# A change to a kernel

A Trainium2 kernel in raw Bass. Each change is traced through the code before it is run; then its result is given, and at the end why.

## The inputs

From the reference program:

~~~python
kernel_name = 'mk_adj_preln_d4_adj_r2_574c8e'
~~~

The reference program's inputs, by name, type and shape:

~~~text
x: float32 [4096, 128]
adj: float32 [4096, 4096]
L0_gnn_W: float32 [128, 128]
L0_gnn_a: float32 [64]
L1_gnn_W_self: float32 [128, 128]
L1_gnn_W_neigh: float32 [128, 128]
L2_gnn_W_msg: float32 [128, 128]
L2_gnn_b_msg: float32 [128]
L2_gnn_W_ih: float32 [384, 128]
L2_gnn_W_hh: float32 [384, 128]
L2_gnn_b_ih: float32 [384]
L2_gnn_b_hh: float32 [384]
L3_gnn_embed: float32 [128, 128]
L3_gnn_layer: float32 [256, 128]
L3_gnn_embed_bias: float32 [128]
L3_gnn_layer_bias: float32 [128]
~~~

## The kernel

This version passes the check below. Parts that the changes do not touch are left out, as marked.

~~~python
import concourse.bass as bass
from concourse import mybir
from contextlib import ExitStack
P = 128
N = 4096
D = 128
NT = N // P
TG = 4
NG = NT // TG
GW = TG * P
HEADS = 4
HD = D // HEADS
SPLIT = 1024.0
EPS_LN = 1e-5
EPS_BALL = 1e-7
MAX_TANH = 1.0 - 1e-6
SERIES_BELOW = 0.25
WIDE_SPREAD = 8.0
PIECE_T = NT // 2
PIECE = PIECE_T * P
NPIECE = 2 * NT
NBUF = 3
DVE_PART = PIECE // 2
ONE_FP8 = float(0x38)
PIECES_STATS, PIECES_PROJ, PIECES_SPLIT, PIECES_MAIN = 1, 1, 1, 5
PIECES_WEIGHTS = 2
FIRST_SPLIT = NG * (PIECES_STATS + PIECES_PROJ) + PIECES_WEIGHTS
FIRST_MAIN = FIRST_SPLIT + NG * PIECES_SPLIT
HI = D + HEADS + 1
LO = D + HEADS
OPW = HI + LO
CHUNKS = N // GW
TURNS_START, TURNS_ROWS, TURNS_MASK, TURNS_LOGITS, TURNS_OUT, TURNS_OPERAND = 3, 11, 3, 3, 4, 7
TURNS_HEAD = 4 + TURNS_LOGITS * CHUNKS + 5 + TURNS_OUT * CHUNKS + 1
TURNS_TILE = TURNS_MASK * CHUNKS + HEADS * TURNS_HEAD
TURN_ROWS = TURNS_START
TURN_ATTEND = TURN_ROWS + TURNS_ROWS * NT
TURN_OPERAND = TURN_ATTEND + TURNS_TILE * NT
TURN_END = TURN_OPERAND + TURNS_OPERAND * NT
MASKED = 1e9
M_SELF, M_NEIGH, M_MSG, M_HR, M_HZ, M_HN, M_EMB, M_TOP, M_BOT = range(9)
NM = 9
M_IH = NM
N_RAW = (NM + 3) * D
R_EMB, R_LAY = 0, D
R_COL = 2 * D
N_ROWS = R_COL + 8
W_TOP = 4096.0
def build_graph_stack(nc, x_rows, adj_pieces, proj, consts0, matrices, vectors, p1_rows, out_rows):
    fp32, fp16, u8, u32 = mybir.dt.float32, mybir.dt.float16, mybir.dt.uint8, mybir.dt.uint32
    fp8 = mybir.dt.float8e4
    ALU = mybir.AluOpType
    ACT = mybir.ActivationFunctionType
    AX = mybir.AxisListType
    import math
    SCALE = 1.0 / math.sqrt(HD)
    with ExitStack() as ctx:
        def sb(name, shape, dt):
            return ctx.enter_context(nc.sbuf_tensor(name, shape, dt))
        def sem(name):
            return ctx.enter_context(nc.semaphore(name))
# ... lines 62 to 65 left out
        region_st = sb("region_st", [P, NBUF * PIECE], fp32)
# ... lines 67 to 90 left out
        def take_words(n):
            at[0] += n
            return region_st[:, at[0] - n:at[0]]
# ... lines 94 to 98 left out
        def work():
            return take_words(GW)
# ... lines 101 to 115 left out
        def col4(i):
            return scr[:, 4 * i:4 * i + 4]
        def tiles(v):
            return v.rearrange("p (t d) -> p t d", d=D)
        def tile(v, t):
            return v[:, t * D:(t + 1) * D]
# ... lines 122 to 125 left out
        Z_ONLY, H_ONLY, BOTH = (0, 1), (1, 2), (0, 2)
        def pair(i, part):
            return scr[:, 4 * (i + part[0]):4 * (i + part[1])]
# ... lines 129 to 152 left out
        acc = ctx.enter_context(nc.psum_tensor("acc", [P, 8, GW], fp32))
# ... lines 154 to 156 left out
        S = {n: sem(n) for n in (
# ... lines 158 to 162 left out
            "top_ready", "topall_ready", "w16_ready", "odd_ready", "odd_sum", "flag_ready", "turn", "gen_in",
            "pre_tr", "pre_hT", "agg_full", "aThi_ready", "aT_ready", "l1_self", "l1_neigh",
            "msg_full", "msg_ready", "gates_full", "rz_ready", "t_ready", "n_ready", "u_ready", "uT_full",
            "relu_ready", "row16hi_ready", "row16_ready", "ssh_ready", "x3_ready", "h3_tr", "h3T_ready", "emb_full", "top_full", "p1_ready", "p1_out", "p1_in",
            "nrmh_ready", "nrme_ready", "nrmz_ready", "sqe_ready", "sqz_ready", "ln_in", "ln_out", "th_in", "th_out", "tha_in", "tha_out",
            "z_ready", "coef_ready", "zs_ready", "bhi_ready", "norms_full", "ssa_ready", "ssc_ready", "p2_full", "v_ready",
            "x4_ready", "out_done")}
        landing = [sem(f"landing{b}") for b in range(NBUF)]
        block = ctx.enter_context(nc.Block())
        def tile_of(g, t):
            return bass.ds(g * TG + t, 1)
        def group_of(g):
            return bass.ds(g * TG, TG)
        class Steps:
            def __init__(self, eng, s):
                self.eng, self.s, self.base, self.g, self.per, self.k = eng, s, 0, 0, 0, 0
            def loop(self, g, per):
                self.g, self.per, self.k = g, per, 0
            def end(self, trips):
                assert self.k == self.per, (self.k, self.per)
                self.base += trips * self.per
                self.g, self.per, self.k = 0, 0, 0
            def step(self, ins):
                ins.then_inc(self.s, 1)
                self.k += 1
                if not self.per:
                    self.base, self.k = self.base + 1, 0
            def settle(self):
                self.eng.wait_ge(self.s, self.base + self.g * self.per + self.k)
            def link(self, ins):
                self.step(ins)
                self.settle()
        @block.sync
        def _(sp):
# ... lines 197 to 203 left out
            def relay_and_refill(r, n_of, b):
                nxt = (b + 1) % NBUF
                sp.wait_ge(landing[nxt], 16 * r + (32 if nxt == 0 else 16))
                sp.sem_inc(S["landed"], 1)
                sp.wait_ge(S["conv_v"], n_of + 1)
                sp.wait_ge(S["conv_s"], n_of + 1)
                sp.dma_start(stage[:, b, :], adj_pieces[bass.ds(n_of + NBUF, 1)].rearrange("a p n -> p (a n)")
                             if not isinstance(n_of, int) else adj_pieces[n_of + NBUF]).then_inc(landing[b], 16)
            rounds = (NPIECE - NBUF) // NBUF
            with sp.Fori(0, rounds) as r:
# ... lines 214 to 245 left out
            def fetch_p1(g):
                buf = p1_in[:, bass.ds(g % 2 * GW, GW)] if not isinstance(g, int) else p1_in[:, g % 2 * GW:(g % 2 + 1) * GW]
                sp.dma_start(tiles(buf), p1_rows[:, group_of(g), :]).then_inc(S["p1_in"], 16)
            def store(g):
                sp.wait_ge(S["x4_ready"], g + 1)
                sp.dma_start(out_rows[:, group_of(g), :], x[:, group_of(g), :]).then_inc(S["out_done"], 16)
# ... lines 252 to 262 left out
        def _(dve):
            v = nc.vector
            me = Steps(dve, S["dve_step"])
            def copy(dst, src):
                return v.tensor_scalar(dst, src, 1.0, None, ALU.mult)
            def convert(n):
                dve.wait_ge(S["landed"], n + 1)
                adj_flat = adj[:].rearrange("p i j n -> p (i j n)")
                src = region_st[:, bass.ds((n % NBUF) * PIECE, DVE_PART)]
                v.tensor_scalar(adj_flat[:, bass.ds(n * PIECE, DVE_PART)], src, ONE_FP8, None, ALU.mult).then_inc(S["conv_v"], 1)
            def anchor():
                v.memset(small[:, 50:51], 0.0)
            def statistics(g):
                anchor()
                for t in range(TG):
                    me.step(v.bn_stats(st[:, t, :], x[:, tile_of(g, t), :].rearrange("p a d -> p (a d)")))
                me.settle()
                anchor()
                for t in range(TG):
                    me.step(v.bn_aggr(mv[:, t, :], st[:, t, :]))
                me.settle()
                me.step(copy(mean[:, group_of(g)].rearrange("p (t a) -> p t a", a=1), mv[:, :, 0:1]))
                v.tensor_scalar(rs[:, group_of(g)].rearrange("p (t a) -> p t a", a=1), mv[:, :, 1:2], EPS_LN,
                                1.0 / SPLIT ** 2, ALU.add, ALU.mult).then_inc(S["ve_ready"], 1)
            def normalised(g, dst, steps=True):
                for t in range(TG):
                    last = v.tensor_scalar(dst(t), x[:, tile_of(g, t), :].rearrange("p a d -> p (a d)"),
                                           mean[:, tile_of(g, t)],
                                           rs[:, tile_of(g, t)], ALU.subtract, ALU.mult)
                    if steps and t < TG - 1:
                        me.step(last)
                return last
# ... lines 295 to 307 left out
            with dve.Fori(0, NG) as g:
                me.loop(g, 2 * TG + 1)
                statistics(g)
                convert(g)
            me.end(NG)
            dve.wait_ge(S["rs_ready"], NG)
            def early_rows(g):
                normalised(g, lambda t: xn_early[:, bass.ds(g % 2, 1), t, :].rearrange("p a d -> p (a d)")
                           if not isinstance(g, int) else xn_early[:, g % 2, t, :], steps=False).then_inc(S["xn0_ready"], 1)
            early_rows(0)
            with dve.Fori(1, NG) as g:
# ... lines 319 to 350 left out
            def attend(g, n, prev):
                last = isinstance(g, int) and g == NG - 1
                for i in range(NPIECE - n if last else 3):
                    convert(n + i)
                    if i == 1 and prev is not None:
                        low_operand(prev, 0, xn, hs_a)
                dve.wait_ge(S["acc_full"], (g + 1) * TG)
                sums = acc[:, bass.ds(g % 2 * TG, TG), :] if not isinstance(g, int) else acc[:, g % 2 * TG:(g % 2 + 1) * TG, :]
                me.step(v.tensor_scalar(deg[:, group_of(g)].rearrange("p (t a) -> p t a", a=1), sums[:, :, D + HEADS:HI],
                                        1.0, None, ALU.mult))
# ... lines 361 to 365 left out
                v.tensor_tensor(xn.rearrange("p t (h d) -> p t h d", d=HD), num, rb, ALU.mult).then_inc(S["acc_read"], 1)
                if not last:
                    convert(n + 3)
                dve.wait_ge(S["acc_read"], g + 1)
                me.link(v.tensor_tensor(x[:, group_of(g), :], x[:, group_of(g), :], xn, ALU.add))
                statistics(g)
                if not last:
                    convert(n + 4)
                high_operand(g, 0, xn)
                if last:
                    low_operand(g, 0, xn, hs_a)
            def high_operand(g, count, xnew):
                dve.wait_ge(S["rs_ready"], g + NG + count + 1)
                normalised(g, lambda t: xnew[:, t, :]).then_inc(S["xnew_ready"], 1)
            def low_operand(g, count, xnew, hs):
                dve.wait_ge(S["hi_ready"], g + count + 1)
                dve.wait_ge(S["xnew_ready"], g + count + 1)
                v.scalar_tensor_tensor(hs[:, group_of(g), 1, :], xnew, 0.0, hs[:, group_of(g), 0, :],
                                       ALU.max, ALU.subtract).then_inc(S["hs_ready"], 1)
                dve.wait_ge(S["hs_ready"], g + count + 1)
            attend(0, FIRST_MAIN, None)
            with dve.Fori(1, NG - 1) as g:
                me.loop(g - 1, 4 + 2 * TG + 1 + TG - 1)
                attend(g, g * PIECES_MAIN + FIRST_MAIN, g - 1)
            me.end(NG - 2)
            attend(NG - 1, (NG - 1) * PIECES_MAIN + FIRST_MAIN, NG - 2)
            def general_attention():
                turn = S["turn"]
                def row_of(v3, i):
                    return v3[:, bass.ds(i, 1), :].rearrange("p a d -> p (a d)")
                def tile_statistics(i, at, scale):
                    dve.wait_ge(turn, at)
                    anchor()
                    v.bn_stats(gst, row_of(x, i)).then_inc(turn, 1)
                    dve.wait_ge(turn, at + 1)
                    anchor()
                    v.bn_aggr(gmv, gst).then_inc(turn, 1)
                    dve.wait_ge(turn, at + 2)
                    v.tensor_scalar(grs, gmv[:, 1:2], EPS_LN, scale, ALU.add, ALU.mult).then_inc(turn, 1)
                    dve.wait_ge(turn, at + 4)
                    v.tensor_scalar(gxn, row_of(x, i), gmv[:, 0:1], grs, ALU.subtract, ALU.mult).then_inc(turn, 1)
# ... lines 407 to 509 left out
            def low_aggregate(g, count):
                dve.wait_ge(S["aThi_ready"], g + count + 1)
                src = agg[:, bass.ds((g + count) % 2, 1), :].rearrange("p a n -> p (a n)")
                v.scalar_tensor_tensor(aT16[:, 1, :], src, 1.0 / SPLIT, aT16[:, 0, :], ALU.mult,
                                       ALU.subtract).then_inc(S["aT_ready"], 1)
            with dve.Fori(0, NG) as g:
# ... lines 516 to 527 left out
                low_operand(g, NG, tiles(dT), hs_b)
            me.end(NG)
            C = col4
            def artanh_start(part):
                nrm, (clipped, floored) = pair(NE_Z, part), (pair(CL, part), pair(NRM, part))
                me.step(v.tensor_scalar(floored, nrm, EPS_BALL, None, ALU.max))
                v.tensor_scalar(clipped, nrm, EPS_BALL, MAX_TANH, ALU.max, ALU.min).then_inc(S["ln_in"], 1)
            def artanh_series(part, count):
                clipped, square, series = pair(CL, part), pair(PP, part), pair(SER, part)
                dve.wait_ge(S["ln_in"], count)
                me.link(v.tensor_tensor(square, clipped, clipped, ALU.mult))
                me.step(v.reciprocal(pair(KAP, part), pair(NRM, part)))
                me.link(v.tensor_scalar(series, square, 1.0 / 11, None, ALU.mult))
                for k in (9, 7, 5, 3):
                    me.link(v.scalar_tensor_tensor(series, series, 1.0 / k, square, ALU.add, ALU.mult))
                me.step(v.scalar_tensor_tensor(series, series, 1.0, clipped, ALU.add, ALU.mult))
                me.step(v.tensor_scalar(pair(MASK, part), clipped, SERIES_BELOW, None, ALU.is_lt))
            def artanh_finish(part, count):
                series, at = pair(SER, part), pair(AT, part)
                dve.wait_ge(S["ln_out"], count)
                me.link(v.tensor_tensor(at, pair(LNP, part), pair(LNM, part), ALU.subtract))
                me.link(v.scalar_tensor_tensor(series, at, -0.5, series, ALU.mult, ALU.add))
                me.link(v.tensor_tensor(series, series, pair(MASK, part), ALU.mult))
                me.link(v.scalar_tensor_tensor(at, at, 0.5, series, ALU.mult, ALU.add))
                me.link(v.tensor_tensor(pair(KAP, part), at, pair(KAP, part), ALU.mult))
            def dots(e_tiles, bias, scale):
                for t in range(TG):
                    me.step(v.tensor_tensor_reduce(out=tile(dve_junk, t), in0=e_tiles(t), in1=bias, scale=scale,
                                                   scalar=0.0, op0=ALU.mult, op1=ALU.add, accum_out=C(DOT)[:, t:t + 1]))
            def exp_argument(kappa):
                me.link(v.tensor_tensor(C(N2), C(NE_E), kappa, ALU.mult))
                v.tensor_scalar(C(N2), C(N2), EPS_BALL, None, ALU.max).then_inc(S["th_in"], 1)
# ... lines 560 to 576 left out
            def ball_rows(e_tiles, bias):
                for t in range(TG):
                    me.step(v.tensor_scalar(tile(z_rows, t), e_tiles(t), C(CA)[:, t:t + 1], None, ALU.mult))
                me.settle()
                for t in range(TG):
                    last = v.scalar_tensor_tensor(tile(z_rows, t), bias, C(CB)[:, t:t + 1], tile(z_rows, t), ALU.mult, ALU.add)
                    if t < TG - 1:
                        me.step(last)
                last.then_inc(S["z_ready"], 1)
            def layer2(a, b, c):
                A, B, E = a is not None, b is not None, c is not None
# ... lines 588 to 594 left out
                if B:
                    dve.wait_ge(S["row16hi_ready"], b + 1)
                    v.scalar_tensor_tensor(row16[:, 1, :, :], tiles(dT), 0.0, row16[:, 0, :, :], ALU.max,
                                           ALU.subtract).then_inc(S["row16_ready"], 1)
                part = BOTH if B and E else H_ONLY if B else Z_ONLY
                count = b + 1 if B else NG + 1
                if E:
                    dve.wait_ge(S["nrmz_ready"], c + 1)
                if B:
                    dve.wait_ge(S["nrmh_ready"], b + 1)
                if B or E:
                    artanh_start(part)
                if B:
                    me.step(copy(ssh[:, group_of(b)], C(SSH)))
                if B or E:
                    artanh_series(part, count)
                if A:
# ... lines 612 to 620 left out
                    v.tensor_tensor(zT, zT, rT, ALU.add).then_inc(S["u_ready"], 1)
                if B or E:
                    artanh_finish(part, count)
                if E:
# ... lines 625 to 646 left out
            with dve.Fori(2, NG) as g:
                me.loop(g - 2, STEPS_2)
                layer2(g, g - 1, g - 2)
            me.end(NG - 2)
            layer2(None, NG - 1, NG - 2)
            layer2(None, None, NG - 1)
            def layer3(a, b):
                A, B = a is not None, b is not None
                def vrow(t):
                    return tile(dT, t)
                if A:
                    low_aggregate(a, 2 * NG)
                if B:
                    dve.wait_ge(S["nrmz_ready"], b + NG + 1)
                    artanh_start(Z_ONLY)
                    artanh_series(Z_ONLY, b + NG + 2)
                if A:
                    dve.wait_ge(S["norms_full"], a + 1)
                    copy(C(SSA), bank[5][:, 0:TG]).then_inc(S["ssa_ready"], 1)
                if B:
                    dots(vrow, b3l, 1.0)
                    artanh_finish(Z_ONLY, b + NG + 2)
                    dve.wait_ge(S["nrme_ready"], b + NG + 1)
                    exp_argument(pair(KAP, Z_ONLY))
                if A:
                    dve.wait_ge(S["nrmh_ready"], a + NG + 1)
                    v.tensor_scalar(C(N2A), C(NE_H), EPS_BALL, None, ALU.max).then_inc(S["tha_in"], 1)
                if B:
                    sum_coefficients(pair(KAP, Z_ONLY), b + NG + 1, y2l)
                if A:
                    dve.wait_ge(S["tha_in"], a + 1)
                    me.link(v.reciprocal(C(BETA), C(N2A)))
                    dve.wait_ge(S["tha_out"], a + 1)
                    me.link(v.tensor_tensor(C(BETA), C(BETA), C(THA), ALU.mult))
                    me.step(v.tensor_scalar(C(COEF), C(BETA), w_unscale[:, M_BOT:M_BOT + 1], None, ALU.mult))
                    me.link(v.tensor_tensor(C(SSC), C(BETA), C(BETA), ALU.mult))
                    me.link(v.tensor_tensor(C(SSC), C(SSC), C(SSA), ALU.mult))
                    v.tensor_tensor(C(SSC), C(SSC), ssh[:, group_of(a)], ALU.add).then_inc(S["ssc_ready"], 1)
                if B:
                    ball_rows(vrow, b3l)
                    dve.wait_ge(S["z_ready"], b + NG + 1)
                    v.tensor_tensor(x[:, group_of(b), :], x[:, group_of(b), :], tiles(z_rows), ALU.add).then_inc(S["x4_ready"], 1)
                if A:
                    dve.wait_ge(S["p1_in"], a * 16 + 16)
                    dve.wait_ge(S["p2_full"], a + 1)
                    for t in range(TG):
                        p1_t = p1_in[:, bass.ds(a % 2 * GW + t * D, D)] if not isinstance(a, int) else \
                            p1_in[:, a % 2 * GW + t * D:a % 2 * GW + (t + 1) * D]
                        last = v.scalar_tensor_tensor(vrow(t), tile(bank[3], t), C(COEF)[:, t:t + 1], p1_t, ALU.mult, ALU.add)
                        if t < TG - 1:
                            me.step(last)
                    last.then_inc(S["v_ready"], 1)
                    dve.wait_ge(S["v_ready"], a + 1)
                if B:
                    dve.wait_ge(S["x4_ready"], b + 1)
            layer3(0, None)
            with dve.Fori(1, NG) as g:
                me.loop(g - 1, STEPS_3)
                layer3(g, g - 1)
            me.end(NG - 1)
            layer3(None, NG - 1)
        @block.gpsimd
        def _(pool):
            q = nc.gpsimd
            def power(dst, src, half):
                return q.tensor_tensor(dst, src, half, ALU.pow)
            pool.wait_ge(S["consts_set"], 1)
            def inverse_deviation(g, count):
                pool.wait_ge(S["ve_ready"], g + count + 1)
                power(rs[:, group_of(g)], rs[:, group_of(g)], mhalf).then_inc(S["rs_ready"], 1)
            with pool.Fori(0, NG) as g:
                inverse_deviation(g, 0)
            pool.wait_ge(S["ext_ready"], 1)
            q.partition_all_reduce(extall, ext, P, bass.bass_isa.ReduceOp.max).then_inc(S["extall_ready"], 1)
            with pool.Fori(0, NG) as g:
                inverse_deviation(g, NG)
            pool.wait_ge(S["flag_ready"], 1)
            general = pool.value_load(flag, min_val=0, max_val=1)
            with pool.If(general > 0):
                for first, per in ((TURN_ROWS, TURNS_ROWS), (TURN_OPERAND, TURNS_OPERAND)):
                    with pool.Fori(0, NT) as i:
                        pool.wait_ge(S["turn"], i * per + (first + 3))
                        power(grs, grs, mhalf[:, 0:1]).then_inc(S["turn"], 1)
                pool.wait_ge(S["turn"], TURN_END + 1)
            pool.wait_ge(S["top_ready"], 1)
            q.partition_all_reduce(topall, top, P, bass.bass_isa.ReduceOp.max).then_inc(S["topall_ready"], 1)
            with pool.Fori(0, NG) as g:
                inverse_deviation(g, 2 * NG)
            def norm_h(g):
                pool.wait_ge(S["ssh_ready"], g + 1)
                power(col4(NE_H), col4(SSH), phalf).then_inc(S["nrmh_ready"], 1)
            def norm_e(g, count):
                pool.wait_ge(S["sqe_ready"], g + count + 1)
                power(col4(NE_E), col4(SSE), phalf).then_inc(S["nrme_ready"], 1)
            def norm_z(g):
                pool.wait_ge(S["sqz_ready"], g + 1)
                power(col4(NE_Z), col4(SSZ), phalf).then_inc(S["nrmz_ready"], 1)
            inverse_deviation(0, 3 * NG)
            with pool.Fori(1, NG) as g:
                norm_h(g - 1)
                norm_e(g - 1, 0)
                inverse_deviation(g, 3 * NG)
                norm_z(g - 1)
            norm_h(NG - 1)
            norm_e(NG - 1, 0)
            norm_z(NG - 1)
            def norms_3(g):
                pool.wait_ge(S["ssa_ready"], g + 1)
                power(col4(NE_H), col4(SSA), phalf).then_inc(S["nrmh_ready"], 1)
                pool.wait_ge(S["ssc_ready"], g + 1)
                power(col4(NE_Z), col4(SSC), phalf).then_inc(S["nrmz_ready"], 1)
            norms_3(0)
            with pool.Fori(1, NG) as g:
                norm_e(g - 1, NG)
                norms_3(g)
            norm_e(NG - 1, NG)
        @block.scalar
        def _(act):
            a = nc.scalar
            def convert(n):
                act.wait_ge(S["landed"], n + 1)
                adj_flat = adj[:].rearrange("p i j n -> p (i j n)")
                a.activation(adj_flat[:, bass.ds(n * PIECE + DVE_PART, PIECE - DVE_PART)],
                             region_st[:, bass.ds((n % NBUF) * PIECE + DVE_PART, PIECE - DVE_PART)], ACT.Copy,
                             scale=ONE_FP8).then_inc(S["conv_s"], 1)
            def relu_rows_T(g):
                act.wait_ge(S["tr0_full"], g + 1)
                dst = hT_early[:, bass.ds(g % 2, 1), :].rearrange("p a n -> p (a n)") if not isinstance(g, int) else hT_early[:, g % 2, :]
                a.activation(dst, bank[4], ACT.Relu, scale=1.0 / SPLIT).then_inc(S["hT0_ready"], 1)
            def projections(g):
                act.wait_ge(S["xp_full"], g + 1)
                for half in range(2):
                    b = bank[5 + half][:, 0:2 * (D + HEADS)].rearrange("p (t c) -> p t c", c=D + HEADS)
                    a.activation(xp[:, bass.ds(g * TG + 2 * half, 2), :], b[:, :, 0:D], ACT.Copy)
                    last = a.activation(w[:, bass.ds(g * TG + 2 * half, 2), :], b[:, :, D:D + HEADS], ACT.Copy)
                last.then_inc(S["xp_read"], 1)
            with act.Fori(0, NG) as g:
                convert(g)
            relu_rows_T(0)
            with act.Fori(1, NG) as g:
                convert(g + NG * PIECES_STATS - 1)
                relu_rows_T(g)
                projections(g - 1)
            projections(NG - 1)
            convert(NG * (PIECES_STATS + PIECES_PROJ) - 1)
            convert(FIRST_SPLIT - 2)
            act.wait_ge(S["shift_ready"], 1)
            for h in range(HEADS):
                wh = w[:, :, h:h + 1].rearrange("p t a -> p (t a)")
                a.activation(wh, wh, ACT.Exp, bias=shift[:, h:h + 1], scale=SCALE).then_inc(S["w_ready"], 1)
            act.wait_ge(S["w_ready"], HEADS)
            a.copy(op0[:, :, D:D + HEADS], w[:]).then_inc(S["whi_ready"], 1)
            convert(FIRST_SPLIT - 1)
            with act.Fori(0, NG) as g:
                act.wait_ge(S["y_ready"], g + 1)
                a.copy(op0[:, group_of(g), 0:D], xp[:, group_of(g), :]).then_inc(S["hi0_ready"], 1)
                convert(g + FIRST_SPLIT)
            def high_part(g, cnt, src, hs, func):
                act.wait_ge(S["xnew_ready"], g + cnt + 1)
                a.activation(hs[:, group_of(g), 0, :], src, func).then_inc(S["hi_ready"], 1)
            convert(FIRST_MAIN)
            with act.Fori(0, NG - 1) as g:
                for i in range(1, PIECES_MAIN):
                    convert(g * PIECES_MAIN + (FIRST_MAIN + i))
                convert(g * PIECES_MAIN + (FIRST_MAIN + PIECES_MAIN))
                high_part(g, 0, xn, hs_a, ACT.Relu)
            for n in range(FIRST_MAIN + (NG - 1) * PIECES_MAIN + 1, NPIECE):
                convert(n)
            high_part(NG - 1, 0, xn, hs_a, ACT.Relu)
            def own_rows_T(g, cnt):
                act.wait_ge(S["pre_tr"], g + cnt + 1)
                a.activation(hT16, tr16, ACT.Copy).then_inc(S["pre_hT"], 1)
            def high_aggregate(g, cnt, square):
                act.wait_ge(S["agg_full"], g + cnt + 1)
                src = agg[:, bass.ds((g + cnt) % 2, 1), :].rearrange("p a n -> p (a n)")
                if square:
                    a.activation(msgT, src, ACT.Square, scale=1.0 / SPLIT)
                a.activation(aT16[:, 0, :], src, ACT.Copy, scale=1.0 / SPLIT).then_inc(S["aThi_ready"], 1)
            def square_sums(src, sums, scale=1.0):
                for t in range(TG):
                    last = a.activation(tile(junk8, t), src(t), ACT.Square, scale=scale, accum_out=sums[:, t:t + 1])
                return last
            def logarithms(part, n):
                act.wait_ge(S["ln_in"], n)
                a.activation(pair(LNP, part), pair(CL, part), ACT.Ln, bias=1.0)
                a.activation(pair(LNM, part), pair(CL, part), ACT.Ln, bias=1.0, scale=-1.0).then_inc(S["ln_out"], 1)
            def tanh_of(n):
                act.wait_ge(S["th_in"], n)
                a.activation(col4(TH), col4(N2), ACT.Tanh).then_inc(S["th_out"], 1)
            act.wait_ge(S["flag_ready"], 1)
            general = act.value_load(flag, min_val=0, max_val=1)
            with act.If(general > 0):
                with act.Fori(0, NT) as i:
                    for h in range(HEADS):
                        k = CHUNKS * TURNS_MASK + h * TURNS_HEAD + 4 + CHUNKS * TURNS_LOGITS + 2
                        act.wait_ge(S["turn"], i * TURNS_TILE + (TURN_ATTEND + k))
                        a.activation(logits, logits, ACT.Exp, bias=gmax, accum_out=gden).then_inc(S["turn"], 1)
                act.wait_ge(S["turn"], TURN_END + 1)
            with act.Fori(0, NG) as g:
                own_rows_T(g, 0)
                high_aggregate(g, 0, False)
                high_part(g, NG, tiles(dT), hs_b, ACT.Relu)
            def layer2(s, b, c):
                A, B, E = s is not None, b is not None, c is not None
                if A:
                    if not (isinstance(s, int) and s == 0):
                        act.wait_ge(S["u_ready"], s)
                    own_rows_T(s, NG)
                    high_aggregate(s, NG, False)
                if B:
                    act.wait_ge(S["xnew_ready"], b + 2 * NG + 1)
                    a.activation(row16[:, 0, :, :], tiles(dT), ACT.Relu).then_inc(S["row16hi_ready"], 1)
                if A:
                    act.wait_ge(S["msg_full"], s + 1)
                    a.activation(msgT, bank[6], ACT.Relu, bias=b_msg, scale=w_unscale[:, M_MSG:M_MSG + 1]).then_inc(S["msg_ready"], 1)
                if E:
                    act.wait_ge(S["z_ready"], c + 1)
                    square_sums(lambda t: tile(z_rows, t), col4(SSZ)).then_inc(S["sqz_ready"], 1)
                if B:
                    act.wait_ge(S["row16_ready"], b + 1)
                    a.activation(dT, dT, ACT.Relu).then_inc(S["relu_ready"], 1)
                    act.wait_ge(S["relu_ready"], b + 1)
                    square_sums(lambda t: tile(dT, t), col4(SSH), 1.0 / SPLIT).then_inc(S["ssh_ready"], 1)
                if A:
                    act.wait_ge(S["gates_full"], s + 1)
                    a.activation(rT, bank[4], ACT.Sigmoid, bias=brz[:, 0:1], scale=w_unsplit[:, M_HR:M_HR + 1])
                    a.activation(zT, bank[5], ACT.Sigmoid, bias=brz[:, 1:2], scale=w_unsplit[:, M_HZ:M_HZ + 1]).then_inc(S["rz_ready"], 1)
                if B:
                    act.wait_ge(S["h3_tr"], b + 1)
                    a.activation(h3T16, tr16, ACT.Copy).then_inc(S["h3T_ready"], 1)
                if A:
                    act.wait_ge(S["t_ready"], s + 1)
                    a.activation(rT, rT, ACT.Tanh, bias=b_ih[:, 2:3]).then_inc(S["n_ready"], 1)
                if B or E:
                    logarithms(BOTH if B and E else H_ONLY if B else Z_ONLY, b + 1 if B else NG + 1)
                if B:
                    act.wait_ge(S["emb_full"], b + 1)
                    square_sums(lambda t: tile(bank[3], t), col4(SSE), w_unsplit[:, M_EMB:M_EMB + 1]).then_inc(S["sqe_ready"], 1)
                    act.wait_ge(S["top_full"], b + 1)
                    act.wait_ge(S["p1_out"], b * 16 + 16)
                    a.activation(p1_sb, bank[4], ACT.Copy, scale=w_unsplit[:, M_TOP:M_TOP + 1]).then_inc(S["p1_ready"], 1)
                    tanh_of(b + 1)
                if E:
                    act.wait_ge(S["coef_ready"], c + 1)
                    act.wait_ge(S["sqz_ready"], c + 1)
                    for t in range(TG):
                        r = tile(z_rows, t)
                        last = a.activation(r, r, ACT.Copy, scale=col4(COEF)[:, t:t + 1])
                    last.then_inc(S["zs_ready"], 1)
                    act.wait_ge(S["zs_ready"], c + 1)
                    a.activation(hs_a[:, group_of(c), 0, :], tiles(z_rows), ACT.Copy).then_inc(S["bhi_ready"], 1)
            act.wait_ge(S["w16_ready"], 1)
            layer2(0, None, None)
            layer2(1, 0, None)
            with act.Fori(2, NG) as g:
                layer2(g, g - 1, g - 2)
            layer2(None, NG - 1, NG - 2)
            layer2(None, None, NG - 1)
            def layer3(c, b):
                A, B = c is not None, b is not None
                if A:
                    high_aggregate(c, 2 * NG, True)
                if B:
                    act.wait_ge(S["v_ready"], b + 1)
                    square_sums(lambda t: tile(dT, t), col4(SSE)).then_inc(S["sqe_ready"], 1)
                    logarithms(Z_ONLY, b + NG + 2)
                    tanh_of(b + NG + 1)
                if A:
                    act.wait_ge(S["tha_in"], c + 1)
                    a.activation(col4(THA), col4(N2A), ACT.Tanh).then_inc(S["tha_out"], 1)
            layer3(0, None)
            with act.Fori(1, NG) as g:
                layer3(g, g - 1)
            layer3(None, NG - 1)
        @block.tensor
        def _(pe):
            mm = nc.tensor.matmul
            adj8 = adj[:].bitcast(fp8)
            def transposes(src, dst):
                for t in range(TG):
                    last = nc.tensor.transpose(dst[:, t * D:(t + 1) * D], src(t), ident[:])
                return last
            def per_tile(srcT, weights, dst):
                for t in range(TG):
                    last = mm(dst[:, t * D:(t + 1) * D], srcT[:, t * D:(t + 1) * D], weights, start=True, stop=True)
                return last
            pe.wait_ge(S["proj_in"], 16)
            mm(bank[4][:, 0:HEADS], pw[:, D:2 * D], pw[:, 2 * D:2 * D + HEADS], start=True, stop=True).then_inc(S["wa_full"], 1)
            pe.wait_ge(S["wa_done"], 1)
            pe.wait_ge(S["c0_in"], 16)
            for g in range(NG):
                pe.wait_ge(S["xn0_ready"], g + 1)
                transposes(lambda t: xn_early[:, g % 2, t, :], bank[4]).then_inc(S["tr0_full"], 1)
                pe.wait_ge(S["hT0_ready"], g + 1)
                if g:
                    pe.wait_ge(S["xp_read"], g)
                for t in range(TG):
                    half, s = t // 2, (t % 2) * (D + HEADS)
                    last = mm(bank[5 + half][:, s:s + D + HEADS], hT_early[:, g % 2, t * D:(t + 1) * D], pwa,
                              start=True, stop=True)
                last.then_inc(S["xp_full"], 1)
            pe.wait_ge(S["wlo_ready"], 1)
            def attend(it, jts):
                for jt in jts:
                    mm(bank[it % (2 * TG)][:, 0:HI], adj8[:, it, jt, :], op0[:, jt, 0:HI], start=(jt == 0), stop=False)
                    last = mm(bank[it % (2 * TG)][:, 0:LO], adj8[:, it, jt, :], op0[:, jt, HI:OPW], start=False,
                              stop=(jt == NT - 1))
                return last
            def tile_is_in(it):
                pe.wait_ge(S["conv_v"], 2 * (it + 1))
                pe.wait_ge(S["conv_s"], 2 * (it + 1))
            for g in range(NG):
                pe.wait_ge(S["op0_ready"], g + 1)
                for it in range(2 * TG):
                    if g == 0:
                        tile_is_in(it)
                    last = attend(it, range(g * TG, (g + 1) * TG))
                    if g == NG - 1:
                        last.then_inc(S["acc_full"], 1)
            for it in range(2 * TG, NT):
                tile_is_in(it)
                if it % TG == 0:
                    pe.wait_ge(S["acc_read"], it // TG - 1)
                attend(it, range(NT)).then_inc(S["acc_full"], 1)
            def split_transposes(src):
                for part in range(2):
                    for t in range(TG):
                        last = nc.tensor.transpose(tr16[:, part, t * D:(t + 1) * D], src(part, t), ident16[:])
                return last
            def rows_times(srcT, m, dst):
                for t in range(TG):
                    for part, other in ((0, 0), (0, 1), (1, 0)):
                        last = mm(tile(dst, t), srcT[:, part, t * D:(t + 1) * D], w16[:, other, m, :],
                                  start=(part + other == 0), stop=(part == 1))
                return last
            def matrix_times(m, srcT, dst, stop=True):
                for other, part in ((0, 0), (0, 1), (1, 0)):
                    last = mm(dst, w16[:, other, m, :], srcT[:, part, :], start=(part + other == 0), stop=(stop and other == 1))
                return last
            def own_transposes(s):
                c = s % NG
                if s == 0:
                    pe.wait_ge(S["w16_ready"], 1)
                hs = hs_a if s < NG else hs_b
                split_transposes(lambda part, t: hs[:, c * TG + t, part, :]).then_inc(S["pre_tr"], 1)
            def own_self(s):
                pe.wait_ge(S["pre_hT"], s + 1)
                if s:
                    pe.wait_ge(S["xnew_ready"], s + NG)
                else:
                    pe.wait_ge(S["w16_ready"], 1)
                rows_times(hT16, M_SELF, bank[4]).then_inc(S["l1_self"], 1)
            def neighbours(s):
                pe.wait_ge(S["aT_ready"], s + 1)
                rows_times(aT16, M_NEIGH, bank[3]).then_inc(S["l1_neigh"], 1)
            def hidden_gates(s):
                pe.wait_ge(S["pre_hT"], s + 1)
                if s > NG:
                    pe.wait_ge(S["rz_ready"], s - NG)
                    pe.wait_ge(S["x3_ready"], s - NG)
                    if s > NG + 1:
                        pe.wait_ge(S["p1_ready"], s - NG - 1)
                else:
                    pe.wait_ge(S["hs_ready"], 2 * NG)
                matrix_times(M_HR, hT16, bank[4], stop=False)
                matrix_times(M_HZ, hT16, bank[5], stop=False)
                matrix_times(M_HN, hT16, bank[7])
            def message(s):
                pe.wait_ge(S["aT_ready"], s + 1)
                if s > NG:
                    pe.wait_ge(S["t_ready"], s - NG)
                matrix_times(M_MSG, aT16, bank[6]).then_inc(S["msg_full"], 1)
            def message_gates(s):
                pe.wait_ge(S["msg_ready"], s - NG + 1)
                mm(bank[4], tile(w_ih, 0), msgT, start=False, stop=True)
                mm(bank[5], tile(w_ih, 1), msgT, start=False, stop=True)
                mm(bank[6], tile(w_ih, 2), msgT, start=True, stop=True).then_inc(S["gates_full"], 1)
            def update_back(s):
                pe.wait_ge(S["u_ready"], s - NG + 1)
                for t in range(TG):
                    last = nc.tensor.transpose(tile(bank[7], t), tile(zT, t), ident[:])
                last.then_inc(S["uT_full"], 1)
            def new_transposes(s):
                pe.wait_ge(S["row16_ready"], s - NG + 1)
                split_transposes(lambda part, t: row16[:, part, t, :]).then_inc(S["h3_tr"], 1)
            def embed(s):
                pe.wait_ge(S["h3T_ready"], s - NG + 1)
                if s > NG:
                    pe.wait_ge(S["z_ready"], s - NG)
                rows_times(h3T16, M_EMB, bank[3]).then_inc(S["emb_full"], 1)
            def own_part(s):
                if s > NG:
                    pe.wait_ge(S["p1_ready"], s - NG)
                if s + 1 < 2 * NG:
                    pe.wait_ge(S["rz_ready"], s - NG + 2)
                rows_times(h3T16, M_TOP, bank[4]).then_inc(S["top_full"], 1)
            def norms(s):
                pe.wait_ge(S["aT_ready"], s + 1)
                for t in range(TG):
                    last = mm(bank[5][:, t:t + 1], tile(msgT, t), ones_col, start=True, stop=True)
                last.then_inc(S["norms_full"], 1)
            def bottom(s):
                pe.wait_ge(S["aT_ready"], s + 1)
                if s == 2 * NG:
                    pe.wait_ge(S["z_ready"], NG)
                rows_times(aT16, M_BOT, bank[3]).then_inc(S["p2_full"], 1)
            own = {1: {44: own_transposes, 56: own_self}, 2: {62: own_transposes}, 3: {}}
            after = {1: {8: neighbours},
                     2: {1: hidden_gates, 6: message, 11: message_gates},
                     3: {11: norms, 13: bottom}}
            late = {15: new_transposes, 26: embed, 32: own_part}
            back = {44: update_back}
            final = {36: update_back, 45: new_transposes, 46: embed, 47: own_part}
            pe.wait_ge(S["acc_read"], NG)
            pe.wait_ge(S["odd_ready"], 1)
            mm(bank[0][0:1, 0:1], odd, ones_col, start=True, stop=True).then_inc(S["odd_sum"], 1)
            pe.wait_ge(S["flag_ready"], 1)
            general = pe.value_load(flag, min_val=0, max_val=1)
            with pe.If(general > 0):
                turn = S["turn"]
                pe.wait_ge(turn, 1)
                mm(bank[0][:, 0:2 * HEADS], gw[:, D:2 * D], gw[:, 2 * D:2 * D + 2 * HEADS], start=True, stop=True).then_inc(turn, 1)
                with pe.Fori(0, NT) as i:
                    at = i * TURNS_ROWS + TURN_ROWS
                    pe.wait_ge(turn, at + 6)
                    nc.tensor.transpose(bank[0][:, 0:D], gxn, ident[:]).then_inc(turn, 1)
                    pe.wait_ge(turn, at + 9)
                    mm(bank[1][:, 0:D], tile(pT, 0), gw[:, 0:D], start=True, stop=True).then_inc(turn, 1)
                with pe.Fori(0, NT) as i:
                    at = i * TURNS_TILE + TURN_ATTEND
                    for c in range(CHUNKS):
                        pe.wait_ge(turn, at + (c * TURNS_MASK + 1))
                        for t in range(TG):
                            last = mm(tile(bank[0], t), a16[:, t * P:(t + 1) * P], ident16[:], start=True, stop=True)
                        last.then_inc(turn, 1)
                    for h in range(HEADS):
                        k = CHUNKS * TURNS_MASK + h * TURNS_HEAD
                        pe.wait_ge(turn, at + (k + 2))
                        mm(bank[1][:, 0:1], tile(pT, 0), wa[:, HEADS + h:HEADS + h + 1],
                           start=True, stop=True).then_inc(turn, 1)
                        for c in range(CHUNKS):
                            pe.wait_ge(turn, at + (k + 4 + c * TURNS_LOGITS))
                            mm(bank[2], wa_wide, hT_all[:, c * GW:(c + 1) * GW], start=True, stop=True).then_inc(turn, 1)
                        k += 4 + CHUNKS * TURNS_LOGITS + 5
                        for c in range(CHUNKS):
                            pe.wait_ge(turn, at + (k + c * TURNS_OUT))
                            transposes(lambda t: logits[:, (c * TG + t) * P:(c * TG + t + 1) * P], bank[3]).then_inc(turn, 1)
                            pe.wait_ge(turn, at + (k + c * TURNS_OUT + 2))
                            for t in range(TG):
                                last = mm(bank[4][:, 0:HD], tile(pT, t), xp[:, c * TG + t, h * HD:(h + 1) * HD],
                                          start=(t == 0), stop=(t == TG - 1))
                            last.then_inc(turn, 1)
                pe.wait_ge(turn, TURN_END + 1)
            for s in range(3 * NG):
                layer, c = s // NG + 1, s % NG
                hs = hs_b if layer == 2 else hs_a
                if s >= 2:
                    pe.wait_ge(S["aT_ready"], s - 1)
                dst = agg[:, s % 2, :].rearrange("p (a b) -> p a b", a=TG)
                for k in range(2 * NT):
                    jt, part = k // 2, k % 2
                    if k and s and k in after[(s - 1) // NG + 1]:
                        after[(s - 1) // NG + 1][k](s - 1)
                    if k in late and NG <= s - 2 < 2 * NG - 1:
                        late[k](s - 2)
                    if k in back and NG <= s - 1 < 2 * NG - 1:
                        back[k](s - 1)
                    if k in final and s == 2 * NG:
                        final[k](s - 1)
                    if k in own[layer]:
                        own[layer][k](s)
                    if c == 0 and jt % TG == 0 and part == 0:
                        pe.wait_ge(S["hs_ready"], (layer - 1) * NG + jt // TG + 1)
                    last = mm(dst, hs[:, jt, part, :], adj8[:, c * TG:(c + 1) * TG, jt, :],
                              start=(k == 0), stop=(k == 2 * NT - 1))
                last.then_inc(S["agg_full"], 1)
            for k in after[3]:
                after[3][k](3 * NG - 1)
def kernel(**inputs):
    import numpy as _np
    import concourse.bacc as _bacc
    from concourse import mybir as _mybir
    from concourse.bass_utils import run_bass_kernel_spmd as _run
    g = {k: _np.asarray(v) for k, v in inputs.items()}
    f = _np.float32
    rows = lambda b: _np.broadcast_to(b[None, :], (P, D))
    blocks = _np.zeros((D, 2 * HEADS), f)
    for h in range(HEADS):
        blocks[h * HD:(h + 1) * HD, h] = g["L0_gnn_a"][:HD]
        blocks[h * HD:(h + 1) * HD, HEADS + h] = g["L0_gnn_a"][HD:]
    arrays = {
        "x_rows": g["x"].reshape(NT, P, D).transpose(1, 0, 2),
        "adj_pieces": g["adj"].reshape(NT, P, 2, PIECE_T, P).transpose(0, 2, 4, 3, 1).reshape(NPIECE, P, PIECE),
        "proj": _np.concatenate([g["L0_gnn_W"], g["L0_gnn_W"].T, blocks], axis=1),
        "consts0": _np.eye(P, dtype=f),
        "matrices": _np.concatenate([
            g["L1_gnn_W_self"], g["L1_gnn_W_neigh"], g["L2_gnn_W_msg"].T, g["L2_gnn_W_hh"].T, g["L3_gnn_embed"],
            g["L3_gnn_layer"][:D], g["L3_gnn_layer"][D:], g["L2_gnn_W_ih"].T], axis=1),
        "vectors": _np.concatenate([
            rows(g["L3_gnn_embed_bias"]), rows(g["L3_gnn_layer_bias"]), g["L2_gnn_b_msg"][:, None],
            g["L2_gnn_b_ih"].reshape(3, D).T, g["L2_gnn_b_hh"].reshape(3, D).T, _np.zeros((P, 1), f)], axis=1),
    }
    arrays = {k: _np.ascontiguousarray(a) for k, a in arrays.items()}
    nc = _bacc.Bacc("TRN2", target_bir_lowering=False, num_devices=1)
    args = [nc.dram_tensor(k, a.shape, _mybir.dt.from_np(a.dtype), kind="ExternalInput").ap() for k, a in arrays.items()]
    p1 = nc.dram_tensor("p1_rows", (P, NT, D), _mybir.dt.float32, kind="Internal").ap()
    out = nc.dram_tensor("out_rows", (P, NT, D), _mybir.dt.float32, kind="ExternalOutput").ap()
    build_graph_stack(nc, *args, p1, out)
    r = _run(nc, [arrays], core_ids=[0])
    return r.results[0]["out_rows"].transpose(1, 0, 2).reshape(N, D)
~~~

## The check

Each version is built for the chip and then run in the instruction-level simulator with its race detector on. The run must end, and the outputs must be finite and agree with the reference within bounds. A version can fail by a data race, a semaphore race, a deadlock, NaN or inf, wrong values, a read of memory that it has not written, or a refusal by the build. The simulator fills memory that was never written with NaN and refuses most reads of bytes that still belong to an earlier tile.

## Change 1, to the kernel above

~~~diff
--- before.py
+++ after.py
@@ -905,6 +905,8 @@
             def layer3(c, b):
                 A, B = c is not None, b is not None
                 if A:
+                    if B:
+                        act.wait_ge(S["p2_full"], b + 1)
                     high_aggregate(c, 2 * NG, True)
                 if B:
                     act.wait_ge(S["v_ready"], b + 1)
@@ -1056,7 +1058,9 @@
                      3: {11: norms, 13: bottom}}
             late = {15: new_transposes, 26: embed, 32: own_part}
             back = {44: update_back}
-            final = {36: update_back, 45: new_transposes, 46: embed, 47: own_part}
+            FIRST, SECOND, THIRD = 2 * NG, 2 * NG + 1, 2 * NG + 2
+            after_first = {8: norms, 9: bottom}
+            after_second = {58: norms, 60: bottom}
             pe.wait_ge(S["acc_read"], NG)
             pe.wait_ge(S["odd_ready"], 1)
             mm(bank[0][0:1, 0:1], odd, ones_col, start=True, stop=True).then_inc(S["odd_sum"], 1)
@@ -1097,31 +1101,48 @@
                                           start=(t == 0), stop=(t == TG - 1))
                             last.then_inc(turn, 1)
                 pe.wait_ge(turn, TURN_END + 1)
-            for s in range(3 * NG):
+            def aggregate(s, first, end):
                 layer, c = s // NG + 1, s % NG
                 hs = hs_b if layer == 2 else hs_a
-                if s >= 2:
+                if s >= 2 and first == 0:
                     pe.wait_ge(S["aT_ready"], s - 1)
                 dst = agg[:, s % 2, :].rearrange("p (a b) -> p a b", a=TG)
-                for k in range(2 * NT):
+                for k in range(first, end):
                     jt, part = k // 2, k % 2
-                    if k and s and k in after[(s - 1) // NG + 1]:
+                    if s == THIRD and k in after_first:
+                        after_first[k](FIRST)
+                    if s == THIRD and k in after_second:
+                        after_second[k](SECOND)
+                    if k and s and s not in (SECOND, THIRD) and k in after[(s - 1) // NG + 1]:
                         after[(s - 1) // NG + 1][k](s - 1)
                     if k in late and NG <= s - 2 < 2 * NG - 1:
                         late[k](s - 2)
                     if k in back and NG <= s - 1 < 2 * NG - 1:
                         back[k](s - 1)
-                    if k in final and s == 2 * NG:
-                        final[k](s - 1)
                     if k in own[layer]:
                         own[layer][k](s)
-                    if c == 0 and jt % TG == 0 and part == 0:
+                    if (c == 0 or s == SECOND) and jt % TG == 0 and part == 0:
                         pe.wait_ge(S["hs_ready"], (layer - 1) * NG + jt // TG + 1)
                     last = mm(dst, hs[:, jt, part, :], adj8[:, c * TG:(c + 1) * TG, jt, :],
                               start=(k == 0), stop=(k == 2 * NT - 1))
-                last.then_inc(S["agg_full"], 1)
-            for k in after[3]:
-                after[3][k](3 * NG - 1)
+                if end == 2 * NT:
+                    last.then_inc(S["agg_full"], 1)
+            for s in range(2 * NG):
+                aggregate(s, 0, 2 * NT)
+            aggregate(FIRST, 0, 36)
+            update_back(FIRST - 1)
+            aggregate(SECOND, 0, 40)
+            aggregate(FIRST, 36, 40)
+            new_transposes(FIRST - 1)
+            embed(FIRST - 1)
+            own_part(FIRST - 1)
+            for k in (40, 48, 56):
+                aggregate(FIRST, k, k + 8)
+                aggregate(SECOND, k, k + 8)
+            for s in range(THIRD, 3 * NG):
+                aggregate(s, 0, 2 * NT)
+            norms(3 * NG - 1)
+            bottom(3 * NG - 1)
 def kernel(**inputs):
     import numpy as _np
     import concourse.bacc as _bacc
~~~

### Trace

1. The diff, hunk by hunk.
   - ScalarE `layer3`: before `high_aggregate(c, 2 * NG, True)`, a new wait on `p2_full >= b + 1` when B holds. It guards the writes of `msgT` and `aT16[:, 0]`.
   - PE tables: `final` is removed. `FIRST, SECOND, THIRD` = 16, 17, 18 appear, with `after_first` {8: norms, 9: bottom} and `after_second` {58: norms, 60: bottom}.
   - PE loop head: it becomes `aggregate(s, first, end)`. The `aT_ready` wait is kept only for `first == 0`.
   - PE loop body: `after` is skipped for s = 17 and 18, the `final` test is gone, and `hs_ready` waits are added for s = 17.
   - PE tail: `agg_full` is incremented only if `end == 2 * NT`. Steps 16 and 17 are interleaved in pieces, and `norms(23)` and `bottom(23)` stay at the end.

2. Coverage of k, with 2*NT = 64. Step 16 runs 0..35, 36..39, 40..47, 48..55, 56..63. Step 17 runs 0..39, 40..47, 48..55, 56..63. Each k occurs once, in ascending order. `start=(k == 0)` fires once per step and `stop` at k = 63. `agg_full` becomes 17 at the end of step 16, then 18 at the end of step 17. Steps 0..15 and 18..23 are whole. The total stays 24, in step order.

3. Which helper calls survive?
   - Step 16 has `after[2]` at k = 1, 6, 11 for 15, and `late` at 15, 26, 32 for 14 (8 <= 14 < 15). All lie in its first piece.
   - `update_back(15)` comes after k = 35, its old place. `new_transposes(15)`, `embed(15)` and `own_part(15)` come after k = 39 instead of at 45..47.
   - Step 17: `late` asks 15 < 15, false; `back` asks 16 < 15, false; `own[3]` is empty.
   - Step 18: `norms(16)`, `bottom(16)`, `norms(17)`, `bottom(17)`. Steps 19..23 serve 18..22 at k = 11 and 13, and the tail serves 23.
   - So `norms_full` and `p2_full` each count 8, in order.

4. Do two open accumulations disturb each other? Both steps write `agg[:, s % 2, :]`: slot 0 for 16, slot 1 for 17. The declaration of `agg` is left out. Each slot is written as TG by 128 fp32 columns, 2048 bytes, exactly a bank's capacity, and one matmul output must stay within one bank. The two slots therefore occupy different banks. The Trainium skill on PSUM says `first_mm` clears only the bank containing the output, on the quadrants written. Step 17's start leaves step 16's partial sums and bits alone. The helpers between them write `bank[7]`, `tr16`, `bank[3]` and `bank[4]`, as such helpers already did amid an open aggregation.

5. Is slot 1 free when step 17 starts early? `pe.wait_ge(S["aT_ready"], s - 1)` asks for 16. That is `low_aggregate` of step 15, the last reader of slot 1, and it follows ScalarE's copy through `aThi_ready`. `message(15)` already required 16 at k = 6 of step 16. The slot is free.

6. Does step 17 read `hs_a` groups before they are written? `(c == 0 or s == SECOND) and jt % TG == 0 and part == 0` waits at k = 0, 8, ..., 56 for 17, 18, ..., 24. Its 40-step piece touches groups 0..4 and waits up to 21. At k = 40 it waits for 22, at 48 for 23, at 56 for 24. Each group is covered. Step 18 follows the wait for 24.

7. Can the interleave deadlock? Value 22 (group 5) belongs to `layer2(7, 6, 5)`, whose PE work for 14 and 15 was issued before k = 36 of step 16. Value 23 belongs to `layer2(None, 7, 6)`, which needs `update_back(15)`, `new_transposes(15)`, `embed(15)` and `own_part(15)`. All are issued before k = 48. Issuing these before the wait for 22 adds no prerequisite: `row16_ready` 8, `h3T_ready` 8, `z_ready` 7 and `p1_ready` 7 do not depend on aggregation 16 or 17. Parts of DVE `layer2` are left out, but the order of these PE helpers is unchanged. No cycle shows here.

8. Are the banks of the moved helpers free? `update_back(15)` waits on `u_ready` 8, after the gates were consumed. `embed(15)` waits for `z_ready` 7 before `bank[3]`, and `own_part(15)` for `p1_ready` 7 before `bank[4]`. The ScalarE gate reads of bank 4 precede `rz_ready`, `t_ready` and hence `u_ready` 8. `tr16` was copied into `h3T16` before `embed(14)` could pass `h3T_ready` 7. These accesses keep their guards.

9. The serious suspicion: `agg_full` 18 no longer implies that `norms(16)` and `bottom(16)` finished. Could ScalarE overwrite `msgT` or `aT16` beneath them? In `layer3(1, 0)` ScalarE now waits for `p2_full >= 1`, incremented by `bottom(16)`, which comes after `norms(16)`. The Trainium skill on TensorE states that MATMULs start and complete in program order, so that increment covers both. DVE's low half waits for `aThi_ready` 18, attached after this wait. For c = 2, `p2_full >= 2` comes from `bottom(17)`, at k = 60 of step 18. Both WARs close.

10. Can that added wait block its own supplier?
   - c = 1: PE starts step 18 after `aT_ready` 17, supplied by the `layer3(0, None)` calls. `norms(16)` at k = 8 asks the same 17. `bottom(16)` at k = 9 also asks `z_ready` 8, from layer 2, finished before `hs_ready` 24. Then `p2_full` = 1.
   - At k = 58 `norms(17)` needs `aT_ready` 18: ScalarE needs `agg_full` 18 (already set), `p2_full` 1, and `tha_in` 1, which DVE and Pool supply after `norms_full` 1. All precede k = 58.
   - c = 4: `bottom(19)` at k = 13 of step 20 waits for `aT_ready` 20, produced in `layer3(3, 2)`; that gives `p2_full` 4.
   - c = 7: `bottom(22)` gives 7 in step 23. `layer3(None, 7)` has A false and no new wait. No circular wait.

11. Does `norms(17)` overwrite `bank[5]`, or `bottom(17)` `bank[3]`, before DVE has read step 16's values? Both wait for `aT_ready` 18. DVE issues `low_aggregate(1)` only after `dve.wait_ge(S["v_ready"], a + 1)` with a = 0. That completion follows the `bank[3]` reads, and the `bank[5]` copy fed the coefficient chain through `ssa_ready` and Pool. Both are consumed.

12. Slot reuse afterwards: step 18 rewrites slot 0 after `aT_ready` 17, which includes Square then Copy on ScalarE and the DVE read. Step 19 rewrites slot 1 after 18. ScalarE seeing `agg_full` at 18 while waiting for 17 is harmless: only PE increments, in order, and none clears. SP's hidden lines are untouched, and `p1_in` is fed by SP.

13. Operands, shapes and engines of every matmul are unchanged. Addition order inside each aggregate is unchanged too, so no value should move. The riskiest new access is ScalarE's write of `msgT` and `aT16` for step 17, while `norms(16)` and `bottom(16)` are still pending. It is closed by `act.wait_ge(S["p2_full"], b + 1)`. No fault was found; the forecast is a pass, with small doubt for the omitted layer 2 lines.

Verdict before the run: it passes the check (chance of passing: 91 in 100).

### Result

The version passed the check.

## Why change 1 passed

A near version failed with a data race:

~~~text
RaceCondition: Single-core race (core 0)
WRITE(region_st) without proper synchronization with prior op READ(region_st) which is PE instruction #4013, but this WRITE is only synchronized with PE instructions through #4009.
Prior Instruction I-8563 :  PE Matmult out=[dt.float32@acc_set+1536:[[4096, 128], [1, 128]]] in=[dt.float16@region_st_set+3472:[[12288, 128], [1, 128]], dt.float16@region_st_set+4080:[[12288, 128], [1, 128]]] start_tensor_calc=False stop_tensor_calc=False tile_size=(128, 128) tile_position=(0, 0) 
[cut]
~~~

From that version to this one:

~~~diff
--- before.py
+++ after.py
@@ -906,4 +906,6 @@
                 A, B = c is not None, b is not None
                 if A:
+                    if B:
+                        act.wait_ge(S["p2_full"], b + 1)
                     high_aggregate(c, 2 * NG, True)
                 if B:
@@ -1058,6 +1060,6 @@
             back = {44: update_back}
             FIRST, SECOND, THIRD = 2 * NG, 2 * NG + 1, 2 * NG + 2
-            after_first = {11: norms, 13: bottom}
-            after_second = {50: norms, 52: bottom}
+            after_first = {8: norms, 9: bottom}
+            after_second = {58: norms, 60: bottom}
             pe.wait_ge(S["acc_read"], NG)
             pe.wait_ge(S["odd_ready"], 1)
~~~

The easiest place to break was ScalarE's write of `aT16[:, 0, :]` for step 17 while `bottom(16)` still reads it. When `bottom(16)` ran inside step 17, `agg_full` 18 came after it. Now `aggregate(SECOND, ...)` ends first and `bottom(16)` runs at k = 9 of step 18, so `agg_full` 18 says nothing about it. The new `act.wait_ge(S["p2_full"], b + 1)` asks for 1. `bottom(16)` increments that on its last matmul, and the Trainium skill on TensorE says MATMULs complete in program order, so `norms(16)` is covered as well.

The near version lacked this wait. Its message names a PE read of `region_st` whose output is at `acc_set+1536`, which is bank 3 at 512 fp32 per bank. Both flags are False, as in the middle term of `rows_times(aT16, M_BOT, bank[3])`. The write was ordered only through #4009. Likely that is the last matmul of `norms(16)`: then come aggregation k = 11 and 12 and the first two matmuls of `bottom(16)`, the second being #4013. That fits `norms_full`, ssa/Pool, `tha_in` as the only chain that reached ScalarE. The writer's engine is cut from the message. The wait closes this pair; moving the helpers from 11/13 and 50/52 does not order it.

On a chip. No chip run of this version is shown, and a pass in the simulator leaves that open.

The trace in hindsight. Step 9 decided it: it noticed that `agg_full` 18 had lost its meaning and closed the write on `p2_full` 1. Step 10 rightly checked that the wait cannot block its supplier. The result settles, for the simulator only, the doubts about deadlock and about values. Steps 7 and 8 rested partly on the left-out lines of DVE `layer2`, and step 4 inferred the bank placement of `agg` from its slices, since its declaration is not printed.

To carry over. When readers of a shared buffer are moved past the increment that used to follow them, check that the next writer still waits, directly or through other engines, for the last moved reader to complete, and that this reader can run without the writer.
